# A change to a kernel

A Trainium2 kernel in raw Bass. Each change is traced through the code before it is run; then its result is given, and at the end why.

## The inputs

From the reference program:

~~~python
kernel_name = 'mk_xattn_ffn_d1_seqx_r8_46d296'
~~~

The reference program's inputs, by name, type and shape:

~~~text
x: float32 [4, 256, 128]
ctx_1024: float32 [4, 1601, 128]
L0_xattn_Wq: float32 [128, 128]
L0_xattn_bq: float32 [128]
L0_xattn_Wk: float32 [128, 128]
L0_xattn_bk: float32 [128]
L0_xattn_Wv: float32 [128, 128]
L0_xattn_bv: float32 [128]
L0_ffn_router_weight: float32 [8, 128]
L0_ffn_router_bias: float32 [8]
L0_ffn_gate_up_proj: float32 [8, 128, 512]
L0_ffn_gate_up_bias: float32 [8, 512]
L0_ffn_down_proj: float32 [8, 256, 128]
L0_ffn_down_bias: float32 [8, 128]
~~~

## The kernel

This version passes the check below. Parts that the changes do not touch are left out, as marked.

~~~python
import numpy as np
import concourse.bass as bass
from concourse import mybir
from contextlib import ExitStack
F32 = mybir.dt.float32
F32R = mybir.dt.float32r
ALU = mybir.AluOpType
ACT = mybir.ActivationFunctionType
AX = mybir.AxisListType
BATCHES, QUERIES, DIM = 4, 256, 128
KEYS = 1601
EXPERTS, HIDDEN, TOP_K = 8, 256, 2
P = 128
TILES = BATCHES * QUERIES // P
TPB = QUERIES // P
KT_FULL = KEYS // P
KT = KT_FULL + 1
K_REST = KEYS - KT_FULL * P
KEYS_EVEN = KEYS + KEYS % 2
SCALE = float(1.0 / np.sqrt(DIM).astype(np.float32))
CLIP = 100.0
EPS = 1e-5
ALPHA, LIMIT = 1.702, 7.0
E_BASE = float(np.float32(np.e))
SILU_LIMIT = float(ALPHA * LIMIT / (1.0 + np.exp(-ALPHA * LIMIT)))
_CW = KEYS // 4 // 2 * 2
SCORE_CHUNKS = [(c * _CW, _CW, _CW) for c in range(3)] + [(3 * _CW, KEYS - 3 * _CW, KEYS_EVEN - 3 * _CW)]
NCH = len(SCORE_CHUNKS)
PREP = [(0, 2), (2, 3), (5, 3)]
CTX_GROUPS = [(t, min(4, KT - t)) for t in range(0, KT, 4)]
PT_GROUPS = [(t, min(2, KT - t)) for t in range(0, KT, 2)]
CTX_FIRST = 4
PAIRS = EXPERTS // 2
WARM_UP = 10
HALF = TILES // 2
HTOK = HALF * P
STEPS = 2 * EXPERTS
PAIR_STEPS = [(0, 0), (1, 0), (0, 1), (1, 1)]
def _transpose_bank_uses():
    order = [("ctx", 0, g) for g in range(len(CTX_GROUPS))]
    for b in range(BATCHES + 1):
        for ctx_part, pt_part in (((0, 1), (0, 1, 2, 3)), ((2, 3), (4, 5, 6))):
            order += [("ctx", b + 1, g) for g in ctx_part if b + 1 < BATCHES]
            order += [("pt", b - 1, g) for g in pt_part if b >= 1]
    seen, found = [0, 0], {}
    for kind, b, g in order:
        found[kind, b, g] = (g % 2, seen[g % 2])
        seen[g % 2] += 1
    return found, seen
T_USE, T_TOTAL = _transpose_bank_uses()
def build(nc, x, ctx_in, att_w, more_w, rows, gu, dn, db, out):
    es = ExitStack()
    with es:
        def sb(name, shape, dt=F32):
            return es.enter_context(nc.sbuf_tensor(name, shape, dt))
        def sem(name):
            return es.enter_context(nc.semaphore(name))
        x_sb = sb("x_sb", [P, TILES, DIM])
        ctx_sb = [sb(f"ctx_sb{b}", [P, KT, DIM]) for b in range(BATCHES)]
        att_sb = sb("att_sb", [P, 2 * DIM + 2])
        wq_sb, wkT_sb, bqk_sb = att_sb[:, 0:DIM], att_sb[:, DIM:2 * DIM], att_sb[:, 2 * DIM:2 * DIM + 2]
        more_sb = sb("more_sb", [P, DIM + EXPERTS + EXPERTS * 4])
        wv_sb, wr_sb, gub_sb = more_sb[:, 0:DIM], more_sb[:, DIM:DIM + EXPERTS], more_sb[:, DIM + EXPERTS:]
        rows_sb = sb("rows_sb", [P, DIM + EXPERTS])
        bv_sb, rb_sb = rows_sb[:, 0:DIM], rows_sb[:, DIM:DIM + EXPERTS]
        bqs_sb = sb("bqs_sb", [P, 1])
        gu_sb = sb("gu_sb", [P, EXPERTS * 2 * HIDDEN])
        gate_bias = sb("gate_bias", [P, EXPERTS * 4])
        up_bias = sb("up_bias", [P, EXPERTS * 4])
        dn_sb = sb("dn_sb", [P, EXPERTS * 2 * DIM])
        db_sb = sb("db_sb", [EXPERTS, DIM])
        ident = sb("ident", [P, P])
        before = sb("before", [P, EXPERTS, EXPERTS])
# ... lines 74 to 80 left out
        shift = sb("shift", [P, TILES])
        xn = sb("xn", [P, TILES, DIM])
        stats2 = sb("stats2", [P, TILES, 6])
        mv2 = sb("mv2", [P, TILES, 2])
        ve2 = sb("ve2", [P, TILES])
        rstd2 = sb("rstd2", [P, TILES])
        xn2 = sb("xn2", [P, TILES, DIM])
        xT = sb("xT", [P, TILES * P])
        qT = sb("qT", [P, TILES * P])
        g_hi = sb("g_hi", [P, TILES * P], F32R)
        g_lo = sb("g_lo", [P, TILES * P], F32R)
        clip_hi = sb("clip_hi", [P, TILES])
        row_max = sb("row_max", [P, TILES, NCH + 1])
        neg_max = sb("neg_max", [P, TILES])
        row_sum = sb("row_sum", [P, TILES])
        inv_sum = sb("inv_sum", [P, TILES])
        ct_hi = [sb(f"ct_hi{i}", [P, KEYS_EVEN], F32R) for i in range(2)]
        ct_lo = [sb(f"ct_lo{i}", [P, KEYS_EVEN], F32R) for i in range(2)]
        sc = sb("sc", [P, TPB, KEYS_EVEN])
        pr = sb("pr", [P, 2, TPB, KEYS_EVEN])
        pT = sb("pT", [P, KT, TPB * P])
        oT = sb("oT", [P, TPB * P])
        xb = sb("xb", [P, TILES, DIM])
        x1 = sb("x1", [P, TILES, DIM])
        x2_hi = sb("x2_hi", [P, TILES * P], F32R)
        x2_lo = sb("x2_lo", [P, TILES * P], F32R)
# ... lines 107 to 109 left out
        lmax = sb("lmax", [P, TILES])
        ex = sb("ex", [P, TILES, EXPERTS])
        esum = sb("esum", [P, TILES])
        esum_inv = sb("esum_inv", [P, TILES])
        prob = sb("prob", [P, TILES, EXPERTS])
        beats = sb("beats", [P, HALF * EXPERTS, EXPERTS])
        ties = sb("ties", [P, HALF * EXPERTS, EXPERTS])
        rank = sb("rank", [P, TILES, EXPERTS])
        w_route = sb("w_route", [P, TILES, EXPERTS])
        w_scaled = sb("w_scaled", [P, TILES * EXPERTS])
        wT = sb("wT", [EXPERTS, TILES * P])
        w_hi = [sb(f"w_hi{i}", [P, 2 * HIDDEN], F32R) for i in range(2)]
        w_lo = [sb(f"w_lo{i}", [P, 2 * HIDDEN], F32R) for i in range(2)]
        gate = sb("gate", [P, 2, 2, HTOK])
        up = sb("up", [P, 2, 2, HTOK])
        act_t = [old[:].rearrange("p (c t) -> p c t", c=2) for old in (xT, qT)]
        y_sb = xn2[:].rearrange("p (k t) d -> p k (t d)", k=2)
        out_sb = xn
        S = [es.enter_context(nc.psum_tensor(f"S{i}", [P, 512], F32)) for i in range(4)]
        T = [es.enter_context(nc.psum_tensor(f"T{i}", [P, 512], F32)) for i in range(2)]
        O = es.enter_context(nc.psum_tensor("O", [P, 512], F32))
        M = es.enter_context(nc.psum_tensor("M", [P, 512], F32))
        BIAS = (O, M)
        bq_scaled = sem("bq_scaled")
        x0_in, x1_in, att_in, more_in = sem("x0_in"), sem("x1_in"), sem("att_in"), sem("more_in")
        ctx_in_s = [sem(f"ctx_in{b}") for b in range(BATCHES)]
        ctx_first_in = sem("ctx_first_in")
        rows_in, db_in, gu_in, dn_in, out_done = sem("rows_in"), sem("db_in"), sem("gu_in"), sem("dn_in"), sem("out_done")
        const_ready = sem("const_ready")
        pad_ready = sem("pad_ready")
        blank_ready = sem("blank_ready")
        var_ready, rstd_ready, xn_ready = sem("var_ready"), sem("rstd_ready"), sem("xn_ready")
        shift_ready = sem("shift_ready")
        stats2_ready, mv2_ready = sem("stats2_ready"), sem("mv2_ready")
        var2_ready, rstd2_ready, xn2_ready = sem("var2_ready"), sem("rstd2_ready"), sem("xn2_ready")
        xT_done, xT_copied, q_done, q_copied = sem("xT_done"), sem("xT_copied"), sem("q_done"), sem("q_copied")
        g_done, g_hi_ready, g_lo_ready = sem("g_done"), sem("g_hi_ready"), sem("g_lo_ready")
        t_done, t_free = [sem("t_done0"), sem("t_done1")], [sem("t_free0"), sem("t_free1")]
        ct_hi_ready = sem("ct_hi_ready")
        s_done, s_free = sem("s_done"), sem("s_free")
        negmax_ready, clipped, p_ready = sem("negmax_ready"), sem("clipped"), sem("p_ready")
        o_done, oT_copied, v_done, x1_ready = sem("o_done"), sem("oT_copied"), sem("v_done"), sem("x1_ready")
        xb_ready, inv_ready = sem("xb_ready"), sem("inv_ready")
        x2_done, x2_hi_ready, x2_lo_ready = sem("x2_done"), sem("x2_hi_ready"), sem("x2_lo_ready")
        r_done, logit_ready, ldiff_ready, exp_ready = sem("r_done"), sem("logit_ready"), sem("ldiff_ready"), sem("exp_ready")
        lmax_ready, esum_ready, esum_inv_ready = sem("lmax_ready"), sem("esum_ready"), sem("esum_inv_ready")
        prob_ready, beats_ready, route_ready = sem("prob_ready"), sem("beats_ready"), sem("route_ready")
        chain = sem("chain")
        w_ready = sem("w_ready")
        w_hi_ready = sem("w_hi_ready")
        ffn_bias_ready = sem("ffn_bias_ready")
        gu_done, silu_ready, up_ready = sem("gu_done"), sem("silu_ready"), sem("up_ready")
        up_clipped, act_ready = sem("up_clipped"), sem("act_ready")
        y_done, y_scaled, y_added = sem("y_done"), sem("y_scaled"), sem("y_added")
# ... lines 164 to 166 left out
        block = es.enter_context(nc.Block())
        x_v = x.rearrange("b (t p) d -> p (b t) d", p=P)
        out_v = out.rearrange("b (t p) d -> p (b t) d", p=P)
        SETUP_CONSTS = 6
        @block.sync
        def _(sp):
            sp.dma_start(x_sb[:, 0:TPB], x_v[:, 0:TPB]).then_inc(x0_in, 16)
            sp.dma_start(x_sb[:, TPB:TILES], x_v[:, TPB:TILES]).then_inc(x1_in, 16)
            for b in range(BATCHES):
                full = ctx_in[b, 0:KT_FULL * P, :].rearrange("(p t) d -> p t d", t=KT_FULL)
                if b == 0:
                    sp.dma_start(ctx_sb[b][:, 0:CTX_FIRST, :], full[:, 0:CTX_FIRST, :]).then_inc(ctx_first_in, 16)
                    full = full[:, CTX_FIRST:, :]
                sp.dma_start(ctx_sb[b][:, KT_FULL - full.shape[1]:KT_FULL, :], full).then_inc(ctx_in_s[b], 16)
                sp.dma_start(ctx_sb[b][0:K_REST, KT_FULL, :], ctx_in[b, KT_FULL * P:KEYS, :]).then_inc(ctx_in_s[b], 16)
                if b == 0:
                    sp.dma_start(rows_sb[:], rows.partition_broadcast(P)).then_inc(rows_in, 16)
                    sp.dma_start(more_sb[:], more_w).then_inc(more_in, 16)
            sp.dma_start(gu_sb[:].rearrange("p (e n) -> p e n", e=EXPERTS), gu.rearrange("e h n -> h e n")).then_inc(gu_in, 16)
            sp.dma_start(dn_sb[:].rearrange("p (e c h) -> p e c h", e=EXPERTS, c=2),
                         dn.rearrange("e (c p) h -> p e c h", p=P)).then_inc(dn_in, 16)
            sp.dma_start(db_sb[:], db).then_inc(db_in, 16)
            sp.wait_ge(first_half_ready, 1)
            sp.dma_start(out_v[:, 0:HALF], out_sb[:, 0:HALF]).then_inc(out_done, 16)
            for t in range(HALF, TILES, 2):
                sp.wait_ge(out_ready, t - HALF + 2)
                sp.dma_start(out_v[:, t:t + 2], out_sb[:, t:t + 2]).then_inc(out_done, 16)
            sp.wait_ge(out_done, 48)
        @block.gpsimd
        def _(pool):
            nc.gpsimd.memset(ident[:], 0.0).then_inc(const_ready, 1)
# ... lines 198 to 201 left out
            def inverse_root(dst, src, n, ready, k, then):
                pool.wait_ge(ready, k)
                nc.gpsimd.tensor_tensor(dst, src, minus_half[:, 0:n], ALU.pow).then_inc(then, 1)
            inverse_root(rstd[:, 0:TPB], ve[:, 0:TPB], TPB, var_ready, 1, rstd_ready)
            for j in range(1, len(PREP)):
                t0, n = PREP[j]
                inverse_root(rstd[:, t0:t0 + n], ve[:, t0:t0 + n], n, var_ready, j + 1, rstd_ready)
# ... lines 209 to 216 left out
            pool.wait_ge(rows_in, 16)
            nc.gpsimd.tensor_tensor(xb[:], x_sb[:], bv_sb.unsqueeze(1).to_broadcast([P, TILES, DIM]),
                                    ALU.add).then_inc(xb_ready, 1)
            def router_exponentials(b):
                s = slice(b * TPB, (b + 1) * TPB)
                pool.wait_ge(ldiff_ready, b + 1)
                nc.gpsimd.tensor_tensor(ex[:, s, :], e_base[:].rearrange("p (t e) -> p t e", e=EXPERTS),
                                        logit[:, s, :], ALU.pow).then_inc(exp_ready, 1)
            for b in range(BATCHES):
                s = slice(b * TPB, (b + 1) * TPB)
                inverse_root(rstd2[:, s], ve2[:, s], TPB, var2_ready, b + 1, rstd2_ready)
            for b in range(HALF // TPB, BATCHES):
                router_exponentials(b)
            def add_expert(step, k):
                _, h = PAIR_STEPS[k]
                pool.wait_ge(y_scaled, step + 1)
                acc = x1[:, h * HALF:(h + 1) * HALF, :].rearrange("p t d -> p (t d)")
                if not isinstance(step, int) or step >= 1:
                    pool.wait_ge(y_added, step)
                nc.gpsimd.tensor_tensor(acc, acc, y_sb[:, k % 2, :], ALU.add).then_inc(y_added, 1)
# ... lines 237 to 248 left out
        def _(act):
            act.dma_start(att_sb[:], att_w).then_inc(att_in, 16)
            act.wait_ge(pad_ready, 1)
            nc.scalar.activation(neg_max[:, 0:1], inv_sum[:, 0:1], ACT.Exp)
            def evict_q(j):
                t0, n = PREP[j]
                act.wait_ge(q_done, j + 1)
                act.wait_ge(bq_scaled, 1)
                nc.scalar.activation(qT[:, t0 * P:(t0 + n) * P], M[:, 0:n * P], ACT.Identity, bias=bqs_sb[:],
                                     scale=SCALE).then_inc(q_copied, 1)
            def normalise(j):
                t0, n = PREP[j]
                act.wait_ge(shift_ready, j)
                for t in range(t0, t0 + n):
                    ins = nc.scalar.activation(xn[:, t, :], x_sb[:, t, :], ACT.Identity, bias=shift[:, t:t + 1],
                                               scale=rstd[:, t:t + 1])
                ins.then_inc(xn_ready, 1)
            def copy_xT(j):
                t0, n = PREP[j]
                act.wait_ge(xT_done, j + 1)
                nc.scalar.activation(xT[:, t0 * P:(t0 + n) * P], M[:, 0:n * P], ACT.Copy).then_inc(xT_copied, 1)
            def split_g(j):
                t0, n = PREP[j]
                act.wait_ge(g_done, j + 1)
                nc.scalar.activation(g_hi[:, t0 * P:(t0 + n) * P], M[:, 0:n * P], ACT.Copy).then_inc(g_hi_ready, 1)
            def split_ctx(b, g):
                t0, n = CTX_GROUPS[g]
                bank, before_it = T_USE["ctx", b, g]
                w = min(n * P, KEYS - t0 * P)
                act.wait_ge(t_done[bank], before_it + 1)
                nc.scalar.activation(ct_hi[b % 2][:, t0 * P:t0 * P + w], T[bank][:, 0:w], ACT.Copy).then_inc(ct_hi_ready, 1)
            def exponentials(b, q):
                n = b * TPB + q
                act.wait_ge(clipped, n + 1)
                act.wait_ge(negmax_ready, n + 1)
                nc.scalar.activation(pr[:, b % 2, q, 0:KEYS], sc[:, q, 0:KEYS], ACT.Exp, bias=neg_max[:, n:n + 1],
                                     accum_out=row_sum[:, n:n + 1]).then_inc(p_ready, 1)
            def copy_pT(b, g):
                t0, n = PT_GROUPS[g]
                bank, before_it = T_USE["pt", b, g]
                rows = P if t0 < KT_FULL else K_REST
                act.wait_ge(t_done[bank], before_it + 1)
                nc.scalar.activation(pT[0:rows, t0:t0 + n, :].rearrange("p t q -> p (t q)"), T[bank][0:rows, 0:n * TPB * P],
                                     ACT.Copy).then_inc(t_free[bank], 1)
            def copy_oT(b):
                act.wait_ge(o_done, b + 1)
                nc.scalar.activation(oT[:], O[:, 0:TPB * P], ACT.Copy).then_inc(oT_copied, 1)
            def split_x2(b):
                act.wait_ge(x2_done, b + 1)
                nc.scalar.activation(x2_hi[:, b * QUERIES:(b + 1) * QUERIES], M[:, 0:QUERIES], ACT.Copy).then_inc(x2_hi_ready, 1)
            copy_xT(0)
            split_ctx(0, 0)
# ... lines 301 to 317 left out
            exponentials(0, 1)
            for b in range(1, BATCHES):
                if b + 1 < len(PREP):
                    copy_xT(b + 1)
                for g in range(4):
                    copy_pT(b - 1, g)
                if b + 1 < len(PREP):
                    evict_q(b + 1)
                if b + 1 < BATCHES:
                    split_ctx(b + 1, 2)
                    split_ctx(b + 1, 3)
                if b >= 2:
                    split_x2(b - 2)
                exponentials(b, 0)
                if b + 1 < len(PREP):
                    split_g(b + 1)
                for g in range(4, len(PT_GROUPS)):
                    copy_pT(b - 1, g)
                exponentials(b, 1)
                copy_oT(b - 1)
                if b + 2 < BATCHES:
                    split_ctx(b + 2, 0)
                    split_ctx(b + 2, 1)
            last = BATCHES - 1
            act.wait_ge(ldiff_ready, HALF // TPB)
            nc.scalar.activation(ex[:, 0:HALF, :], logit[:, 0:HALF, :], ACT.Exp).then_inc(exp_ready, 1)
            def silus(step, k, col, ih):
                act.wait_ge(gu_done, step * 4 + 2 * ih + 1)
                if not isinstance(step, int) or step >= 2:
                    act.wait_ge(act_ready, step * 2 + ih - 3)
                nc.scalar.activation(gate[:, k % 2, ih, :], S[2 * ih][:], ACT.Silu, bias=gate_bias[:, bass.ds(col + ih, 1)],
                                     scale=ALPHA).then_inc(silu_ready, 1)
            def ups(step, k, col, ih):
                act.wait_ge(gu_done, step * 4 + 2 * ih + 2)
                nc.scalar.activation(up[:, k % 2, ih, :], S[2 * ih + 1][:], ACT.Relu,
                                     bias=up_bias[:, bass.ds(col + 2 + ih, 1)]).then_inc(up_ready, 1)
            def expert(step, k, col):
                for ih in range(2):
                    silus(step, k, col, ih)
                    ups(step, k, col, ih)
            def copy_wT(h):
                act.wait_ge(wT_done, h + 1)
                nc.scalar.activation(wT[:, h * HTOK:(h + 1) * HTOK], BIAS[h][0:EXPERTS, :], ACT.Copy).then_inc(wT_copied, 1)
            def scale_y(step, k, e):
                _, h = PAIR_STEPS[k]
                act.wait_ge(y_done, step + 1)
                if not isinstance(step, int) or step >= 2:
                    act.wait_ge(y_added, step - 1)
                for t in range(HALF):
                    n = h * HALF + t
                    ins = nc.scalar.activation(y_sb[:, k % 2, t * DIM:(t + 1) * DIM], T[k % 2][:, t * DIM:(t + 1) * DIM],
                                               ACT.Copy, scale=w_scaled[:, bass.ds(e * TILES + n, 1)])
                ins.then_inc(y_scaled, 1)
            for g in range(3):
                copy_pT(last, g)
            act.wait_ge(ffn_bias_ready, 1)
            silus(0, 0, 0, 0)
            ups(0, 0, 0, 0)
# ... lines 376 to 386 left out
            for k in range(4):
                e, h = PAIR_STEPS[k]
                act.wait_ge(route_ready, h + 1)
                scale_y(k, k, e)
                s = k + 2
                e, h = PAIR_STEPS[s % 4]
                expert(s, s % 4, (s // 4 * 2 + e) * 4)
            with act.Fori(1, PAIRS - 1) as i:
                for k in range(4):
                    scale_y(i * 4 + k, k, i * 2 + PAIR_STEPS[k][0])
# ... lines 397 to 409 left out
        def _(dve):
            links = [0]
            def link(ins):
                links[0] += 1
                ins.then_inc(chain, 1)
                dve.wait_ge(chain, links[0])
            def moments(src, st, m, v, t0, n, then, negated=None):
                for t in range(t0, t0 + n):
                    ins = nc.vector.bn_stats(st[:, t, :], src[:, t, :])
                link(ins)
                for t in range(t0, t0 + n):
                    ins = nc.vector.bn_aggr(m[:, t, :], st[:, t, :])
                link(ins)
                if negated is not None:
                    nc.vector.tensor_scalar(negated[:, t0:t0 + n], m[:, t0:t0 + n, 0], -1.0, None, ALU.mult)
                nc.vector.tensor_scalar(v[:, t0:t0 + n], m[:, t0:t0 + n, 1], EPS, None, ALU.add).then_inc(then, 1)
            def normalise(dst, src, m, r, t0, n, ready, k, then):
                dve.wait_ge(ready, k)
                for t in range(t0, t0 + n):
                    ins = nc.vector.tensor_scalar(dst[:, t, :], src[:, t, :], m[:, t, 0:1], r[:, t:t + 1],
                                                  ALU.subtract, ALU.mult)
                ins.then_inc(then, 1)
            def split_g(j):
                t0, n = PREP[j]
                s = slice(t0 * P, (t0 + n) * P)
                dve.wait_ge(g_hi_ready, j + 1)
                nc.vector.tensor_tensor(g_lo[:, s], M[:, 0:n * P], g_hi[:, s].bitcast(F32), ALU.subtract)
                nc.vector.tensor_scalar(clip_hi[:, t0:t0 + n], M[:, 3 * P:3 * P + n], -1.0, CLIP, ALU.mult, ALU.add)
                nc.vector.tensor_scalar(row_max[:, t0:t0 + n, NCH], M[:, 3 * P:3 * P + n], -1.0, -CLIP,
                                        ALU.mult, ALU.add).then_inc(g_lo_ready, 1)
            def split_ctx(b, g):
                t0, n = CTX_GROUPS[g]
                bank, _ = T_USE["ctx", b, g]
                w = min(n * P, KEYS - t0 * P)
                s = slice(t0 * P, t0 * P + w)
                dve.wait_ge(ct_hi_ready, b * len(CTX_GROUPS) + g + 1)
                nc.vector.tensor_tensor(ct_lo[b % 2][:, s], T[bank][:, 0:w], ct_hi[b % 2][:, s].bitcast(F32),
                                        ALU.subtract).then_inc(t_free[bank], 1)
            def clip_scores(b, q, chunks=range(NCH)):
                n = b * TPB + q
                if chunks[0] == 0:
                    dve.wait_ge(g_lo_ready, prep_of(n) + 1)
                    if b >= 1:
                        dve.wait_ge(p_ready, n - TPB + 1)
                for c in chunks:
                    c0, w, _ = SCORE_CHUNKS[c]
                    dve.wait_ge(s_done, n * NCH + c + 1)
                    nc.vector.tensor_scalar(sc[:, q, c0:c0 + w], S[c][:, 0:w], clip_hi[:, n:n + 1], None, ALU.min, ALU.max,
                                            accum_out=row_max[:, n, c:c + 1]).then_inc(s_free, 1)
            def finish_scores(b, q, between=None):
                n = b * TPB + q
                dve.wait_ge(s_free, (n + 1) * NCH)
                nc.vector.tensor_reduce(neg_max[:, n:n + 1], row_max[:, n, :], AX.X, ALU.max, negate=True).then_inc(negmax_ready, 1)
                if between:
                    between()
                nc.vector.tensor_scalar(sc[:, q, 0:KEYS], sc[:, q, 0:KEYS], row_max[:, n, NCH:NCH + 1], None,
                                        ALU.max).then_inc(clipped, 1)
            def invert_sums(b):
                s = slice(b * TPB, (b + 1) * TPB)
                dve.wait_ge(p_ready, (b + 1) * TPB)
                nc.vector.reciprocal(inv_sum[:, s], row_sum[:, s]).then_inc(inv_ready, 1)
            def residual(b):
                dve.wait_ge(inv_ready, b + 1)
                dve.wait_ge(v_done, b + 1)
                dve.wait_ge(xb_ready, 1)
                for q in range(TPB):
                    n = b * TPB + q
                    ins = nc.vector.scalar_tensor_tensor(x1[:, n, :], O[:, q * DIM:(q + 1) * DIM], inv_sum[:, n:n + 1],
                                                         xb[:, n, :], ALU.mult, ALU.add)
                ins.then_inc(x1_ready, 1)
            def residual_stats(b):
                dve.wait_ge(x1_ready, b + 1)
                for n in range(b * TPB, (b + 1) * TPB):
                    ins = nc.vector.bn_stats(stats2[:, n, :], x1[:, n, :])
                ins.then_inc(stats2_ready, 1)
            def residual_mean(b):
                dve.wait_ge(stats2_ready, b + 1)
                for n in range(b * TPB, (b + 1) * TPB):
                    ins = nc.vector.bn_aggr(mv2[:, n, :], stats2[:, n, :])
                ins.then_inc(mv2_ready, 1)
            def residual_variance(b):
                s = slice(b * TPB, (b + 1) * TPB)
                dve.wait_ge(mv2_ready, b + 1)
                nc.vector.tensor_scalar(ve2[:, s], mv2[:, s, 1], EPS, None, ALU.add).then_inc(var2_ready, 1)
            def residual_moments(b):
                residual_stats(b)
                residual_mean(b)
                residual_variance(b)
            def split_x2(b):
                s = slice(b * QUERIES, (b + 1) * QUERIES)
                dve.wait_ge(x2_hi_ready, b + 1)
                nc.vector.tensor_tensor(x2_lo[:, s], M[:, 0:QUERIES], x2_hi[:, s].bitcast(F32),
                                        ALU.subtract).then_inc(x2_lo_ready, 1)
            def add_router_bias(b):
                s = slice(b * TPB, (b + 1) * TPB)
                dve.wait_ge(r_done, b + 1)
                dve.wait_ge(rows_in, 16)
                nc.vector.tensor_tensor(logit[:, s, :], M[:, 0:TPB * EXPERTS].rearrange("p (t e) -> p t e", e=EXPERTS),
                                        rb_sb.unsqueeze(1).to_broadcast([P, TPB, EXPERTS]), ALU.add).then_inc(logit_ready, 1)
            def logit_maximum(b):
                s = slice(b * TPB, (b + 1) * TPB)
                dve.wait_ge(logit_ready, b + 1)
                nc.vector.tensor_reduce(lmax[:, s], logit[:, s, :], AX.X, ALU.max).then_inc(lmax_ready, 1)
            def logit_differences(b):
                s = slice(b * TPB, (b + 1) * TPB)
                dve.wait_ge(lmax_ready, b + 1)
                nc.vector.tensor_tensor(logit[:, s, :], logit[:, s, :],
                                        lmax[:, s].unsqueeze(2).to_broadcast([P, TPB, EXPERTS]),
                                        ALU.subtract).then_inc(ldiff_ready, 1)
            def half(h):
                return slice(h * HALF, (h + 1) * HALF)
            def sum_exponentials(h):
                s = half(h)
                dve.wait_ge(exp_ready, 1 + 2 * h)
                nc.vector.tensor_reduce(esum[:, s], ex[:, s, :], AX.X, ALU.add).then_inc(esum_ready, 1)
            def invert_exponentials(h):
                s = half(h)
                dve.wait_ge(esum_ready, h + 1)
                nc.vector.reciprocal(esum_inv[:, s], esum[:, s]).then_inc(esum_inv_ready, 1)
            def route_probabilities(h):
                s = half(h)
                dve.wait_ge(esum_inv_ready, h + 1)
                nc.vector.tensor_tensor(prob[:, s, :], ex[:, s, :], esum_inv[:, s].unsqueeze(2).to_broadcast([P, HALF, EXPERTS]),
                                        ALU.mult).then_inc(prob_ready, 1)
            def route_compare(h):
                s = half(h)
                cube = [P, HALF, EXPERTS, EXPERTS]
                b4 = beats[:].rearrange("p (t e) j -> p t e j", e=EXPERTS)
                t4 = ties[:].rearrange("p (t e) j -> p t e j", e=EXPERTS)
                other, own = prob[:, s, :].unsqueeze(2).to_broadcast(cube), prob[:, s, :].unsqueeze(3).to_broadcast(cube)
                dve.wait_ge(const_ready, SETUP_CONSTS)
                dve.wait_ge(prob_ready, h + 1)
                link(nc.vector.tensor_tensor(t4, other, own, ALU.is_equal))
                nc.vector.tensor_tensor(b4, other, own, ALU.is_gt)
                link(nc.vector.tensor_tensor(t4, t4, before[:].unsqueeze(1).to_broadcast(cube), ALU.mult))
                nc.vector.tensor_tensor(beats[:], beats[:], ties[:], ALU.add).then_inc(beats_ready, 1)
            def route_weights(h):
                s = half(h)
                dve.wait_ge(beats_ready, h + 1)
                link(nc.vector.tensor_reduce(rank[:, s, :], beats[:].rearrange("p (t e) j -> p t e j", e=EXPERTS), AX.X, ALU.add))
                link(nc.vector.scalar_tensor_tensor(w_route[:, s, :], rank[:, s, :], float(TOP_K), prob[:, s, :],
                                                    ALU.is_lt, ALU.mult))
                nc.vector.tensor_scalar(w_scaled[:].rearrange("p (e t) -> p t e", t=TILES)[:, s, :], w_route[:, s, :],
                                        1.0 / ALPHA, None, ALU.mult).then_inc(route_ready, 1)
            def split_w_hi(e, buf, steps=0):
                if not isinstance(steps, int) or steps:
                    dve.wait_ge(gu_done, steps * 4)
                nc.vector.tensor_copy(w_hi[buf][:], gu_sb[:, bass.ds(e * (2 * HIDDEN), 2 * HIDDEN)]).then_inc(w_hi_ready, 1)
            def split_w_lo(e, buf):
                dve.wait_ge(w_hi_ready, e + 1)
                nc.vector.tensor_tensor(w_lo[buf][:], gu_sb[:, bass.ds(e * (2 * HIDDEN), 2 * HIDDEN)],
                                        w_hi[buf][:].bitcast(F32), ALU.subtract).then_inc(w_ready, 1)
            def prep_of(n):
                return next(j for j, (t0, m) in enumerate(PREP) if t0 <= n < t0 + m)
# ... lines 564 to 634 left out
            def clip_ups(step, k, ih):
                dve.wait_ge(up_ready, step * 2 + ih + 1)
                nc.vector.tensor_scalar(up[:, k % 2, ih, :], up[:, k % 2, ih, :], 2.0 * LIMIT, 1.0 - LIMIT,
                                        ALU.min, ALU.add).then_inc(up_clipped, 1)
            def product(step, k, ih):
                dve.wait_ge(up_clipped, step * 2 + ih + 1)
                dve.wait_ge(silu_ready, step * 2 + ih + 1)
                if not isinstance(step, int) or step >= 2:
                    dve.wait_ge(y_done, step - 1)
                nc.vector.scalar_tensor_tensor(act_t[k % 2][:, ih, :], gate[:, k % 2, ih, :], SILU_LIMIT,
                                               up[:, k % 2, ih, :], ALU.min, ALU.mult).then_inc(act_ready, 1)
            def expert(step, k, split=None):
                clip_ups(step, k, 0)
                product(step, k, 0)
                clip_ups(step, k, 1)
                if split is not None:
                    split_w_hi(split, k % 2, step + 1)
                product(step, k, 1)
                if split is not None:
                    split_w_lo(split, k % 2)
# ... lines 655 to 701 left out
            def add_bias(h):
                dve.wait_ge(db_done, h + 1)
                dve.wait_ge(y_added, STEPS - 3)
                s = slice(h * HALF, (h + 1) * HALF)
                nc.vector.tensor_tensor(x1[:, s, :], BIAS[h][:].rearrange("p (t d) -> p t d", d=DIM), x1[:, s, :],
                                        ALU.add).then_inc(bias_added, 1)
            add_bias(0)
# ... lines 709 to 712 left out
            for t in range(HALF):
                n = HALF + t
                w = (EXPERTS - 2) * TILES + n
                nc.vector.scalar_tensor_tensor(x1[:, n, :], T[0][:, t * DIM:(t + 1) * DIM], w_scaled[:, w:w + 1],
                                               x1[:, n, :], ALU.mult, ALU.add).then_inc(y_tile_added, 1)
            for t in range(HALF):
# ... lines 719 to 721 left out
                w = (EXPERTS - 1) * TILES + n
                nc.vector.scalar_tensor_tensor(out_sb[:, n, :], S[t][:, 0:DIM], w_scaled[:, w:w + 1],
                                               x1[:, n, :], ALU.mult, ALU.add).then_inc(out_ready, 1)
        @block.tensor
        def _(pe):
            def three(dst, a_hi, a_lo, b_hi, b_lo):
                nc.tensor.matmul(dst, a_hi, b_hi, start=True, stop=False)
                nc.tensor.matmul(dst, a_hi, b_lo, start=False, stop=False)
                return nc.tensor.matmul(dst, a_lo, b_hi, start=False, stop=True)
            def transpose_xn(j):
                t0, n = PREP[j]
                if j == 0:
                    pe.wait_ge(const_ready, 3)
                else:
                    pe.wait_ge(g_lo_ready, j)
                pe.wait_ge(xn_ready, j + 1)
                for t in range(n):
                    ins = nc.tensor.transpose(M[:, t * P:(t + 1) * P], xn[:, t0 + t, :], ident[:])
                ins.then_inc(xT_done, 1)
            def project_q(j):
                t0, n = PREP[j]
                pe.wait_ge(att_in, 16)
                pe.wait_ge(xT_copied, j + 1)
                nc.tensor.matmul(M[:, 0:n * P], wq_sb, xT[:, t0 * P:(t0 + n) * P], start=True, stop=True).then_inc(q_done, 1)
            def fold_keys(j):
                t0, n = PREP[j]
                pe.wait_ge(q_copied, j + 1)
                nc.tensor.matmul(M[:, 0:n * P], wkT_sb, qT[:, t0 * P:(t0 + n) * P], start=True, stop=True)
                for t in range(n):
                    ins = nc.tensor.matmul(M[:, 3 * P + t:3 * P + t + 1], qT[:, (t0 + t) * P:(t0 + t + 1) * P],
                                           bqk_sb[:, 1:2], start=True, stop=True)
                ins.then_inc(g_done, 1)
            def transpose_ctx(b, g):
                t0, n = CTX_GROUPS[g]
                bank, before_it = T_USE["ctx", b, g]
                if b == 0 and t0 + n <= CTX_FIRST:
                    pe.wait_ge(ctx_first_in, 16)
                else:
                    pe.wait_ge(ctx_in_s[b], 32)
                if before_it:
                    pe.wait_ge(t_free[bank], before_it)
                for t in range(t0, t0 + n):
                    rows = P if t < KT_FULL else K_REST
                    ins = nc.tensor.transpose(T[bank][:, (t - t0) * P:(t - t0) * P + rows], ctx_sb[b][0:rows, t, :],
                                              ident[0:rows, 0:rows])
                ins.then_inc(t_done[bank], 1)
            def scores(b, q, chunks):
                n = b * TPB + q
                tok = slice(n * P, (n + 1) * P)
                if n == 0 and chunks[0] == 0:
                    pe.wait_ge(pad_ready, 1)
                if chunks[0] == 0:
                    pe.wait_ge(g_lo_ready, next(j for j, (t0, m) in enumerate(PREP) if t0 <= n < t0 + m) + 1)
                for c in chunks:
                    c0, _, w = SCORE_CHUNKS[c]
                    if q == 0:
                        bank, before_it = T_USE["ctx", b, (c0 + w - 1) // P // CTX_GROUPS[0][1]]
                        pe.wait_ge(t_free[bank], before_it + 1)
                    if n:
                        pe.wait_ge(s_free, (n - 1) * NCH + c + 1)
                    three(S[c][:, 0:w], g_hi[:, tok], g_lo[:, tok], ct_hi[b % 2][:, c0:c0 + w],
                          ct_lo[b % 2][:, c0:c0 + w]).then_inc(s_done, 1)
            def transpose_p(b, g):
                t0, n = PT_GROUPS[g]
                bank, before_it = T_USE["pt", b, g]
                pe.wait_ge(p_ready, (b + 1) * TPB)
                pe.wait_ge(t_free[bank], before_it)
                for t in range(t0, t0 + n):
                    rows = P if t < KT_FULL else K_REST
                    for q in range(TPB):
                        at = ((t - t0) * TPB + q) * P
                        ins = nc.tensor.transpose(T[bank][0:rows, at:at + P], pr[:, b % 2, q, t * P:t * P + rows], ident[:])
                ins.then_inc(t_done[bank], 1)
            def weighted_sum(b, g):
                t0, n = PT_GROUPS[g]
                bank, before_it = T_USE["pt", b, g]
                pe.wait_ge(t_free[bank], before_it + 1)
                if g == 0 and b:
                    pe.wait_ge(x1_ready, b)
                for t in range(t0, t0 + n):
                    rows = P if t < KT_FULL else K_REST
                    ins = nc.tensor.matmul(O[:, 0:TPB * P], ctx_sb[b][0:rows, t, :], pT[0:rows, t, :],
                                           start=(t == 0), stop=(t == KT - 1))
                if t == KT - 1:
                    ins.then_inc(o_done, 1)
            def project_v(b):
                pe.wait_ge(more_in, 16)
                pe.wait_ge(oT_copied, b + 1)
                for q in range(TPB):
                    ins = nc.tensor.matmul(O[:, q * DIM:(q + 1) * DIM], oT[:, q * P:(q + 1) * P], wv_sb, start=True, stop=True)
                ins.then_inc(v_done, 1)
            def transpose_x2(b):
                pe.wait_ge(xn2_ready, b + 1)
                if b:
                    pe.wait_ge(logit_ready, b)
                for q in range(TPB):
                    ins = nc.tensor.transpose(M[:, q * P:(q + 1) * P], xn2[:, b * TPB + q, :], ident[:])
                ins.then_inc(x2_done, 1)
            def router(b):
                pe.wait_ge(x2_lo_ready, b + 1)
                for q in range(TPB):
                    tok = slice((b * TPB + q) * P, (b * TPB + q + 1) * P)
                    ins = three(M[:, q * EXPERTS:(q + 1) * EXPERTS], x2_hi[:, tok], x2_lo[:, tok], wr_hi[:], wr_lo[:])
                ins.then_inc(r_done, 1)
# ... lines 826 to 835 left out
            def sum_part(b, part):
                for g in range(3) if part == 0 else range(3, len(PT_GROUPS)):
                    if part == 1 and g + 1 < len(PT_GROUPS):
                        transpose_p(b, g + 1)
                    weighted_sum(b, g)
                    if part == 0 and g < 2:
                        transpose_p(b, g + 2)
            scores(0, 0, range(NCH))
            transpose_xn(1)
            transpose_ctx(1, 0)
            transpose_ctx(1, 1)
            project_q(1)
            scores(0, 1, range(NCH))
            transpose_ctx(1, 2)
            transpose_ctx(1, 3)
            fold_keys(1)
            for b in range(1, BATCHES):
                if b + 1 < BATCHES:
                    transpose_ctx(b + 1, 0)
                    transpose_ctx(b + 1, 1)
                scores(b, 0, [0, 1])
                if 2 <= b < BATCHES - 1:
                    project_v(b - 2)
                scores(b, 0, [2])
                if b == BATCHES - 1:
                    project_v(b - 2)
                if b >= 2:
                    transpose_p(b - 1, 0)
                    transpose_p(b - 1, 1)
                scores(b, 0, [3])
                if b + 1 < len(PREP):
                    transpose_xn(b + 1)
                if b == 1:
                    transpose_p(0, 0)
                    transpose_p(0, 1)
                sum_part(b - 1, 0)
                if b + 1 < len(PREP):
                    project_q(b + 1)
                if b + 1 < BATCHES:
# ... lines 875 to 885 left out
            def gate_up(step, k, ih, loads):
# ... lines 887 to 891 left out
                for part in range(2):
                    if isinstance(step, int) and step == 0:
                        if ih == 0 and part == 0:
                            pe.wait_ge(s_free, TILES * NCH)
                    else:
                        pe.wait_ge(up_ready if part else silu_ready, step * 2 + ih - 1)
                    col = slice((part * 2 + ih) * P, (part * 2 + ih + 1) * P)
                    three(S[2 * ih + part][:], w_hi[buf][:, col], w_lo[buf][:, col], x2_hi[:, tok], x2_lo[:, tok]).then_inc(gu_done, 1)
            def down(step, k, e, tiles_apart=False):
# ... lines 901 to 904 left out
                for t in range(HALF):
                    for ih in range(2):
                        if t == 0:
                            pe.wait_ge(act_ready, step * 2 + ih + 1)
                        dst = S[t][:, 0:DIM] if tiles_apart else T[k % 2][:, t * DIM:(t + 1) * DIM]
                        ins = nc.tensor.matmul(dst, act_t[k % 2][:, ih, t * P:(t + 1) * P],
                                               dn_sb[:, bass.ds((e * 2 + ih) * DIM, DIM)], start=(ih == 0), stop=(ih == 1))
                    if tiles_apart:
                        ins.then_inc(y_tile_done, 1)
                if not tiles_apart:
                    ins.then_inc(y_done, 1)
            def transpose_weights(h):
                pe.wait_ge(route_ready, h + 1)
                for t in range(HALF):
                    ins = nc.tensor.transpose(BIAS[h][0:EXPERTS, t * P:(t + 1) * P], w_route[:, h * HALF + t, :], ident[:])
                ins.then_inc(wT_done, 1)
            def routed_bias(h):
                pe.wait_ge(db_in, 16)
                pe.wait_ge(wT_copied, h + 1)
                for t in range(HALF):
                    n = h * HALF + t
                    ins = nc.tensor.matmul(BIAS[h][:, t * DIM:(t + 1) * DIM], wT[:, n * P:(n + 1) * P], db_sb[:],
                                           start=True, stop=True)
                ins.then_inc(db_done, 1)
# ... lines 929 to 939 left out
            gate_up(1, 1, 1, 2)
            pe.wait_ge(x1_ready, BATCHES)
            transpose_weights(0)
            transpose_x2(last)
# ... lines 944 to 958 left out
            i = PAIRS - 1
            pe.wait_ge(logit_ready, BATCHES)
            transpose_weights(1)
            for k in range(4):
                down(i * 4 + k, k, i * 2 + PAIR_STEPS[k][0], tiles_apart=(k == 3))
                s = k + 2
                if s < 4:
                    for ih in range(2):
                        gate_up(i * 4 + s, s, ih, i * 2 + PAIR_STEPS[s][0] + 1)
                if k == 0:
                    routed_bias(1)
def kernel(x, ctx_1024, L0_xattn_Wq, L0_xattn_bq, L0_xattn_Wk, L0_xattn_bk, L0_xattn_Wv, L0_xattn_bv,
           L0_ffn_router_weight, L0_ffn_router_bias, L0_ffn_gate_up_proj, L0_ffn_gate_up_bias,
           L0_ffn_down_proj, L0_ffn_down_bias):
    import concourse.bacc as bacc
    from concourse.bass_utils import run_bass_kernel_spmd
    a = np.ascontiguousarray
    arrays = {
        "in_x": a(x), "in_ctx": a(ctx_1024),
        "in_att_w": a(np.concatenate([L0_xattn_Wq, np.asarray(L0_xattn_Wk).T, np.asarray(L0_xattn_bq)[:, None],
                                      np.asarray(L0_xattn_bk)[:, None]], axis=1)),
        "in_more_w": a(np.concatenate([L0_xattn_Wv, np.asarray(L0_ffn_router_weight).T,
                                       np.asarray(L0_ffn_gate_up_bias).reshape(EXPERTS * 4, P).T], axis=1)),
        "in_rows": a(np.concatenate([L0_xattn_bv, L0_ffn_router_bias])),
        "in_gu": a(L0_ffn_gate_up_proj), "in_dn": a(L0_ffn_down_proj), "in_db": a(L0_ffn_down_bias),
    }
    nc = bacc.Bacc("TRN2", target_bir_lowering=False, num_devices=1)
    args = [nc.dram_tensor(n, v.shape, mybir.dt.from_np(v.dtype), kind="ExternalInput").ap() for n, v in arrays.items()]
    out = nc.dram_tensor("out_x", (BATCHES, QUERIES, DIM), F32, kind="ExternalOutput").ap()
    build(nc, *args, out)
    r = run_bass_kernel_spmd(nc, [arrays], core_ids=[0])
    return r.results[0]["out_x"]
~~~

## The check

Each version is built for the chip and then run in the instruction-level simulator with its race detector on. The run must end, and the outputs must be finite and agree with the reference within bounds. A version can fail by a data race, a semaphore race, a deadlock, NaN or inf, wrong values, a read of memory that it has not written, or a refusal by the build. The simulator fills memory that was never written with NaN and refuses most reads of bytes that still belong to an earlier tile. The race detector takes semaphore waits and drains, with what follows from them, as order. Queue order serves between TensorE's matmuls and transposes, except in the row-tile case below; on another engine it does not order a compute instruction's write after an earlier compute instruction's read, whatever the distance. It also counts as data races, when nothing orders them, two engines on one PSUM bank and 32-partition quadrant, reads included; two matmuls from different row tiles of one tiling mode into one bank and quadrant; and two Pool instructions in which different Q7 cores both read or both write the same 16 partitions, the cores being counted from each operand's start partition. A wait on an engine's compute instruction covers its earlier compute instructions. Most reads of SBUF or PSUM bytes last written under another tensor's name are refused, padding included.

## Change 1, to the kernel above

~~~diff
--- before.py
+++ after.py
@@ -30,6 +30,7 @@
 CTX_GROUPS = [(t, min(4, KT - t)) for t in range(0, KT, 4)]
 PT_GROUPS = [(t, min(2, KT - t)) for t in range(0, KT, 2)]
 CTX_FIRST = 4
+KEYS_LOADED = (2, 3)
 PAIRS = EXPERTS // 2
 WARM_UP = 10
 HALF = TILES // 2
@@ -40,7 +41,7 @@
     order = [("ctx", 0, g) for g in range(len(CTX_GROUPS))]
     for b in range(BATCHES + 1):
         for ctx_part, pt_part in (((0, 1), (0, 1, 2, 3)), ((2, 3), (4, 5, 6))):
-            order += [("ctx", b + 1, g) for g in ctx_part if b + 1 < BATCHES]
+            order += [("ctx", b + 1, g) for g in ctx_part if b + 1 < BATCHES and b + 1 not in KEYS_LOADED]
             order += [("pt", b - 1, g) for g in pt_part if b >= 1]
     seen, found = [0, 0], {}
     for kind, b, g in order:
@@ -48,7 +49,7 @@
         seen[g % 2] += 1
     return found, seen
 T_USE, T_TOTAL = _transpose_bank_uses()
-def build(nc, x, ctx_in, att_w, more_w, rows, gu, dn, db, out):
+def build(nc, x, ctx_in, ctxT_in, att_w, more_w, rows, gu, dn, db, out):
     es = ExitStack()
     with es:
         def sb(name, shape, dt=F32):
@@ -122,6 +123,7 @@
         w_lo = [sb(f"w_lo{i}", [P, 2 * HIDDEN], F32R) for i in range(2)]
         gate = sb("gate", [P, 2, 2, HTOK])
         up = sb("up", [P, 2, 2, HTOK])
+        keysT = {b: old[:].rearrange("p k c t -> p (k c t)")[:, 0:KEYS_EVEN] for b, old in zip(KEYS_LOADED, (gate, up))}
         act_t = [old[:].rearrange("p (c t) -> p c t", c=2) for old in (xT, qT)]
         y_sb = xn2[:].rearrange("p (k t) d -> p k (t d)", k=2)
         out_sb = xn
@@ -134,6 +136,7 @@
         x0_in, x1_in, att_in, more_in = sem("x0_in"), sem("x1_in"), sem("att_in"), sem("more_in")
         ctx_in_s = [sem(f"ctx_in{b}") for b in range(BATCHES)]
         ctx_first_in = sem("ctx_first_in")
+        keysT_in = {b: sem(f"keysT_in{b}") for b in KEYS_LOADED}
         rows_in, db_in, gu_in, dn_in, out_done = sem("rows_in"), sem("db_in"), sem("gu_in"), sem("dn_in"), sem("out_done")
         const_ready = sem("const_ready")
         pad_ready = sem("pad_ready")
@@ -145,7 +148,7 @@
         xT_done, xT_copied, q_done, q_copied = sem("xT_done"), sem("xT_copied"), sem("q_done"), sem("q_copied")
         g_done, g_hi_ready, g_lo_ready = sem("g_done"), sem("g_hi_ready"), sem("g_lo_ready")
         t_done, t_free = [sem("t_done0"), sem("t_done1")], [sem("t_free0"), sem("t_free1")]
-        ct_hi_ready = sem("ct_hi_ready")
+        ct_hi_ready, keys_lo_ready = sem("ct_hi_ready"), sem("keys_lo_ready")
         s_done, s_free = sem("s_done"), sem("s_free")
         negmax_ready, clipped, p_ready = sem("negmax_ready"), sem("clipped"), sem("p_ready")
         o_done, oT_copied, v_done, x1_ready = sem("o_done"), sem("oT_copied"), sem("v_done"), sem("x1_ready")
@@ -179,6 +182,8 @@
                     full = full[:, CTX_FIRST:, :]
                 sp.dma_start(ctx_sb[b][:, KT_FULL - full.shape[1]:KT_FULL, :], full).then_inc(ctx_in_s[b], 16)
                 sp.dma_start(ctx_sb[b][0:K_REST, KT_FULL, :], ctx_in[b, KT_FULL * P:KEYS, :]).then_inc(ctx_in_s[b], 16)
+                if b + 1 in KEYS_LOADED:
+                    sp.dma_start(keysT[b + 1], ctxT_in[b + 1]).then_inc(keysT_in[b + 1], 16)
                 if b == 0:
                     sp.dma_start(rows_sb[:], rows.partition_broadcast(P)).then_inc(rows_in, 16)
                     sp.dma_start(more_sb[:], more_w).then_inc(more_in, 16)
@@ -273,10 +278,20 @@
                 nc.scalar.activation(g_hi[:, t0 * P:(t0 + n) * P], M[:, 0:n * P], ACT.Copy).then_inc(g_hi_ready, 1)
             def split_ctx(b, g):
                 t0, n = CTX_GROUPS[g]
+                if b in KEYS_LOADED:
+                    return split_keysT(b, g)
                 bank, before_it = T_USE["ctx", b, g]
                 w = min(n * P, KEYS - t0 * P)
                 act.wait_ge(t_done[bank], before_it + 1)
                 nc.scalar.activation(ct_hi[b % 2][:, t0 * P:t0 * P + w], T[bank][:, 0:w], ACT.Copy).then_inc(ct_hi_ready, 1)
+            def split_keysT(b, g):
+                t0, n = CTX_GROUPS[g]
+                w = min(n * P, KEYS - t0 * P)
+                if g == 0:
+                    act.wait_ge(keysT_in[b], 16)
+                    act.wait_ge(s_done, (b - 1) * TPB * NCH)
+                nc.scalar.activation(ct_hi[b % 2][:, t0 * P:t0 * P + w], keysT[b][:, t0 * P:t0 * P + w],
+                                     ACT.Copy).then_inc(ct_hi_ready, 1)
             def exponentials(b, q):
                 n = b * TPB + q
                 act.wait_ge(clipped, n + 1)
@@ -439,10 +454,14 @@
                                         ALU.mult, ALU.add).then_inc(g_lo_ready, 1)
             def split_ctx(b, g):
                 t0, n = CTX_GROUPS[g]
-                bank, _ = T_USE["ctx", b, g]
                 w = min(n * P, KEYS - t0 * P)
                 s = slice(t0 * P, t0 * P + w)
                 dve.wait_ge(ct_hi_ready, b * len(CTX_GROUPS) + g + 1)
+                if b in KEYS_LOADED:
+                    nc.vector.tensor_tensor(ct_lo[b % 2][:, s], keysT[b][:, s], ct_hi[b % 2][:, s].bitcast(F32),
+                                            ALU.subtract).then_inc(keys_lo_ready, 1)
+                    return
+                bank, _ = T_USE["ctx", b, g]
                 nc.vector.tensor_tensor(ct_lo[b % 2][:, s], T[bank][:, 0:w], ct_hi[b % 2][:, s].bitcast(F32),
                                         ALU.subtract).then_inc(t_free[bank], 1)
             def clip_scores(b, q, chunks=range(NCH)):
@@ -752,6 +771,8 @@
                                            bqk_sb[:, 1:2], start=True, stop=True)
                 ins.then_inc(g_done, 1)
             def transpose_ctx(b, g):
+                if b in KEYS_LOADED:
+                    return
                 t0, n = CTX_GROUPS[g]
                 bank, before_it = T_USE["ctx", b, g]
                 if b == 0 and t0 + n <= CTX_FIRST:
@@ -774,7 +795,10 @@
                     pe.wait_ge(g_lo_ready, next(j for j, (t0, m) in enumerate(PREP) if t0 <= n < t0 + m) + 1)
                 for c in chunks:
                     c0, _, w = SCORE_CHUNKS[c]
-                    if q == 0:
+                    if q == 0 and b in KEYS_LOADED:
+                        pe.wait_ge(keys_lo_ready, KEYS_LOADED.index(b) * len(CTX_GROUPS)
+                                   + (c0 + w - 1) // P // CTX_GROUPS[0][1] + 1)
+                    elif q == 0:
                         bank, before_it = T_USE["ctx", b, (c0 + w - 1) // P // CTX_GROUPS[0][1]]
                         pe.wait_ge(t_free[bank], before_it + 1)
                     if n:
@@ -973,8 +997,13 @@
     import concourse.bacc as bacc
     from concourse.bass_utils import run_bass_kernel_spmd
     a = np.ascontiguousarray
+    ctx = np.asarray(ctx_1024)
+    ctxT = np.zeros((BATCHES, DIM, KEYS_EVEN), np.float32)
+    ctxT[:, :, 0:KT_FULL * P] = (ctx[:, 0:KT_FULL * P].reshape(BATCHES, P, KT_FULL, DIM)
+                                 .transpose(0, 3, 2, 1).reshape(BATCHES, DIM, KT_FULL * P))
+    ctxT[:, :, KT_FULL * P:KEYS] = ctx[:, KT_FULL * P:].transpose(0, 2, 1)
     arrays = {
-        "in_x": a(x), "in_ctx": a(ctx_1024),
+        "in_x": a(x), "in_ctx": a(ctx_1024), "in_ctxT": ctxT,
         "in_att_w": a(np.concatenate([L0_xattn_Wq, np.asarray(L0_xattn_Wk).T, np.asarray(L0_xattn_bq)[:, None],
                                       np.asarray(L0_xattn_bk)[:, None]], axis=1)),
         "in_more_w": a(np.concatenate([L0_xattn_Wv, np.asarray(L0_ffn_router_weight).T,
~~~

### Trace

**Step 1. Hunks in order.**
- `KEYS_LOADED = (2, 3)` is a new constant.
- `_transpose_bank_uses` drops the `ctx` uses of batches 2 and 3. This alters `T_USE`, `T_TOTAL`, and counts on `t_done` and `t_free`.
- `build` gains `ctxT_in`.
- `keysT` gives 1602-column views of `gate` (batch 2) and `up` (batch 3).
- New semaphores are `keysT_in` and `keys_lo_ready`.
- SP issues two new DMAs, at b = 1 and b = 2, before the next batch's `ctx_sb` load.
- ACT gains `split_keysT`, which reads `keysT` and writes `ct_hi`.
- DVE `split_ctx` reads `keysT` for batches 2 and 3 and increments `keys_lo_ready`.
- PE `transpose_ctx` returns at once for batches 2 and 3.
- PE `scores` waits on `keys_lo_ready` instead of `t_free` for those batches.
- The host builds `ctxT` and passes it as `in_ctxT`.

**Step 2. Shapes and values of the new input.**
`gate` and `up` hold 2*2*512 = 2048 fp32 per partition, and 1602 are taken. `ctxT_in[b]` is [128, 1602], which matches. No SBUF is added.

The old column t*128+p came from `ctx_sb[p, t]`, whose source row is p*12+t (`"(p t) d -> p t d"`). The host reshapes to (B, 128, 12, 128) and transposes with (0, 3, 2, 1), so column t*128+p holds row p*12+t. The remaining 65 keys follow at column 1536. The values agree. The dictionary order x, ctx, ctxT, att matches the signature of `build`.

**Step 3. The semaphores of the split.**
There are 4 groups: (0,4), (4,4), (8,4), (12,1). ACT in the printed loop runs (2,2), (2,3), (3,0), (3,1) at b = 1, then (3,2), (3,3) at b = 2. `ct_hi_ready` still counts one per group, so DVE's `b * len(CTX_GROUPS) + g + 1` holds: 9..12 for batch 2 and 13..16 for batch 3.

`keys_lo_ready` reaches 1..4 for batch 2 and 5..8 for batch 3. The chunks end at columns 399, 799, 1199 and 1601, in groups 0, 1, 2 and 3, so PE waits for 1..4 and 5..8. Each count has one source engine in order.

**Step 4. Is `ct_hi[b % 2]` overwritten while PE reads it?**
The wait is `act.wait_ge(s_done, (b - 1) * TPB * NCH)`. For b = 2 this is 8, the eight score chunks of batch 0. For b = 3 it is 16, through batch 1. These are the previous users of each buffer. DVE's write of `ct_lo` follows ACT through `ct_hi_ready`, so it inherits the order. DVE's own earlier reads of `ct_hi` precede those scores. This closes.

**Step 5. Can the new ACT wait deadlock?**
The old ACT wait was on a transpose that PE issued after `scores(b-2, 1)`. The new wait asks only for those scores. It needs less from PE than before, and SP issues the key loads without waiting on anything printed. No cycle appears.

**Step 6. Reuse of `gate` and `up` by the FFN.**
ACT and DVE read `keysT`, and later ACT writes `gate` through `silus`. Queue order on ACT does not order a write after a read, so a wait chain is required. ACT's read increments `ct_hi_ready`, and DVE waits for it. DVE increments `keys_lo_ready`, PE waits for it, and the scores increment `s_done`. DVE clips and increments `clipped`, and ACT waits at `act.wait_ge(clipped, n + 1)` before any `silus`. The chain closes for both batches. The bytes are written by DMA under the names `gate` and `up`, and ACT waits `keysT_in[b]` at 16 before the first read.

**Step 7. T bank counts.**
Without `ctx` uses of batches 2 and 3, bank 0 sees the pt groups 0, 2, 4, 6 and bank 1 sees 1, 3, 5 after the batch 1 transposes. `transpose_p` waits `t_free[bank]` at every earlier use, so each bank stays serial. `T_TOTAL` is derived from the same list; its consumers are not printed.

**Step 8. What waits did the removed block carry?**
The skipped body of `transpose_ctx` held `pe.wait_ge(ctx_in_s[b], 32)`. This was PE's wait for the arrival of `ctx_sb[b]`, and `ctx_sb[2]` and `ctx_sb[3]` are still read by PE. `weighted_sum` issues `nc.tensor.matmul(O[:, 0:TPB * P], ctx_sb[b][0:rows, t, :], pT[0:rows, t, :], ...)`.

Its own waits are `t_free[bank]` and, at g = 0, `x1_ready`. Neither concerns the DMA. Does anything else printed wait on `ctx_in_s[2]` or `ctx_in_s[3]`? No line does; the only wait on that list is the one now skipped. The diff adds none elsewhere, and the omitted lines are unchanged.

**Step 9. Could another DMA's wait stand in?**
`keysT_in[2]` belongs to a load issued before `ctx_sb[2]`'s load: SP issues batch 1's context, then keys 2, then batch 2's context, then keys 3, then batch 3's context. So keys 3 comes before `ctx_sb[3]`, and its completion says nothing of that load.

For batch 2, keys 3 is issued afterwards on the same queue. For batch 3, only `gu`, `dn` and `db` come later, on semaphores of their own. The DMA page of the Trainium skill says that completion is not FIFO per issuing engine, and that the author's ordering is the completion semaphore of the DMA in question.

It also says that a semaphore write lands after earlier writes from the same SDMA engine, so with all 16 engines used a later load may physically cover an earlier one. That gives no wait on the semaphore of the context load.

**Step 10. The first bad access by hand.**
`weighted_sum(2, 0)` runs in `sum_part(2, 0)` at b = 3. PE has waited `p_ready` 6, the `t_free` counts and `x1_ready` 2. It then reads `ctx_sb[2][0:128, 0, :]`, written by the SP DMA that increments `ctx_in_s[2]`. No engine on that chain has waited on this semaphore. `weighted_sum(3, g)` repeats the same with `ctx_sb[3]`. Batches 0 and 1 keep their waits. The data probably lands early enough for right values, so the fault is a missing wait rather than visibly stale data.

**Step 11. Weighing.**
The key path itself closes: the reuse of `ct_hi`, the aliasing of `gate` and `up`, and the counts. The fault is the lost wait on `ctx_in_s[2]` and `ctx_in_s[3]`, which leaves PE's reads of `ctx_sb[2]` and `ctx_sb[3]` with no wait on those semaphores. A read of unwritten bytes needs a very late DMA and ranks below it. The residual doubt is whether a later load on the same queue counts as cover. The forecast is a data race.

Verdict before the run: it fails with a data race (chance of passing: 8 in 100).

### Result

The version failed with a semaphore race.

~~~text
SemaphoreRace: The program ends on core 0 but no engine of the core is ordered after these semaphore increments. Wait for each on core 0 before the program ends (a plain Pool drain also waits for Pool's own DMAs):
  semaphore $107 ctx_in2: SP (I-63) (incremented it to 32)
  semaphore $108 ctx_in3: SP (I-66) (incremented it to 32)
~~~

## Trying a fix

Step 8 found it: `$107 ctx_in2` and `$108 ctx_in3`, each brought to 32 by SP's two context loads, lost their only printed wait, `pe.wait_ge(ctx_in_s[b], 32)`. Restoring it in `weighted_sum`, the remaining reader, avoids holding PE earlier than needed.

~~~diff
--- before.py
+++ after.py
@@ -821,4 +821,6 @@
                 bank, before_it = T_USE["pt", b, g]
                 pe.wait_ge(t_free[bank], before_it + 1)
+                if g == 0 and b in KEYS_LOADED:
+                    pe.wait_ge(ctx_in_s[b], 32)
                 if g == 0 and b:
                     pe.wait_ge(x1_ready, b)
~~~

PE waits for both 16-count loads before the first matmul on `ctx_sb[2]` or `ctx_sb[3]`, which orders the reads and every increment. The new key loads already have `keysT_in` waits. SP issues the context loads without a printed wait, so a deadlock is unlikely. The remaining risk is a fault that the semaphore message hid: the left-out users of `T_TOTAL`, `gate` or `up`. The last batch's `weighted_sum` call is likely among left-out lines. Chance of passing: 86 in 100.

The patched version passed the check.

The run confirms that the wait clears the message and that nothing hidden follows in this check; the patched version was not run on a chip. It cures the fault: PE now waits for the context loads before their bytes are read. The loaded keys stay. The same wait before the early return in `transpose_ctx` would also serve, at an earlier point of PE's queue.

## Why change 1 failed

The deciding rule comes from the message: some engine must be ordered after every DMA's semaphore increment before the program ends. Before the change, the wait in `transpose_ctx` served twice: PE consumed the increments there, and its later `weighted_sum` inherited the order.

Chip harm is unclear. The DMA page gives a dependent reader only an awaited completion semaphore, yet an SDMA engine's semaphore write lands after all its earlier writes. PE reaches `sum_part(2, 0)` only after waits resting on `keysT_in[3]`, whose 128-partition load follows `ctx_sb[2]`'s; this likely covers batch 2. For batch 3 the deciding waits are left out.

The trace in hindsight. Step 8 found the lost wait, but step 10 turned it into the wrong failure: "No engine on that chain has waited on this semaphore" was taken to mean that the detector must report the matmul's read. Step 9 set aside the cover by a later load. The message lists `ctx_in2`, although ACT waited on the later `keysT_in[3]`. Step 11 went on to forecast a data race, which is the wrong kind: it weighed only the reads and left out the increments. The message names no read of `ctx_sb`; why the increments and not that read were reported is not shown.

What no step visited was the program's end. `sp.wait_ge(out_done, 48)` is SP's last printed wait, and it does not stand for the context loads. The check given beforehand names semaphore races, but not this rule about the end. Step 9's "only `gu`, `dn` and `db` come later" also omitted the output DMAs on SP.

To carry over. When a change skips a block that holds the only wait on a DMA's semaphore while the DMA stays, keep a wait ahead of the remaining reader, and check that some engine is ordered after each increment before the program ends.
